# Edge-weight path reworked: exponential taken straight from the score row on ScalarE, clamp and adjacency mask moved after it on VectorE, chunk loops of both engines unrolled

A Trainium2 kernel in raw Bass, reviewed for correctness before it was run.

## The reference

~~~python
import numpy as np
import jax
import jax.numpy as jnp
def _softmax(x, axis=-1):
    return jax.nn.softmax(x, axis=axis)
def _gelu(x):
    return jax.nn.gelu(x, approximate=True)
def _silu(x):
    return jax.nn.silu(x)
def _sigmoid(x):
    return jax.nn.sigmoid(x)
def _layernorm(x, axis=-1, eps=1e-05):
    m = jnp.mean(x, axis=axis, keepdims=True)
    v = jnp.var(x, axis=axis, keepdims=True)
    return (x - m) / jnp.sqrt(v + eps)
def _scatter_add(tgt, idx, src, axis=0):
    return tgt.at[idx].add(src)
def _segment_sum(src, seg, n):
    return jax.ops.segment_sum(src, seg, n)
kernel_name = 'mk_adj_preln_d1_adj_r2_ff9b28'
def setup_inputs(seed: int=0):
    np.random.seed(seed)
    _w = jnp.asarray
    def _rec_inputs():
        import jax
        import jax.numpy as jnp
        _gk = jax.random.key(seed)
        x = -0.0005963 + 1.001 * jax.random.normal(jax.random.fold_in(_gk, 1), (2048, 256), jnp.float32)
        _w = (1.0 + jnp.arange(2048, dtype=jnp.float32)) ** (-0.5)
        _w = _w / _w.mean()
        _pij = jnp.clip(0.0078125 * _w[:, None] * _w[None, :], 0.0, 1.0)
        _a = jax.random.uniform(jax.random.fold_in(_gk, 2), (2048, 2048)) < _pij
        _af = _a.astype(jnp.float32)
        adj = _af
        return (x, adj)
    x, adj = _rec_inputs()
    def _L0_gnn_setup():
        import jax, jax.numpy as jnp
        import numpy as np
        N = 3072
        D_IN = 256
        D_OUT = 256
        DENSITY = 0.005
        key = jax.random.key(seed)
        ks = jax.random.split(key, 12)
        x = jax.random.normal(ks[0], (N, D_IN), dtype=jnp.float32)
        adj_a = (jax.random.uniform(ks[1], (N, N)) < DENSITY).astype(jnp.float32)
        adj_b = (jax.random.uniform(ks[2], (N, N)) < DENSITY).astype(jnp.float32)
        W_sa = jax.random.normal(ks[3], (D_IN, D_OUT), dtype=jnp.float32) * (1.414 / np.sqrt(D_IN + D_OUT))
        a_sa = jax.random.normal(ks[4], (1, 2 * D_OUT), dtype=jnp.float32) * (1.414 / np.sqrt(1 + 2 * D_OUT))
        stdv = 1.0 / np.sqrt(D_OUT)
        W_gcnb = jax.random.uniform(ks[5], (D_IN, D_OUT), minval=-stdv, maxval=stdv, dtype=jnp.float32)
        b_gcnb = jax.random.uniform(ks[6], (D_OUT,), minval=-stdv, maxval=stdv, dtype=jnp.float32)
        s = 1.0 / np.sqrt(2 * D_IN)
        Wa = jax.random.uniform(ks[7], (1, 2 * D_IN), minval=-s, maxval=s, dtype=jnp.float32)
        ba = jax.random.uniform(ks[8], (1,), minval=-s, maxval=s, dtype=jnp.float32)
        Wb = jax.random.uniform(ks[9], (1, 2 * D_IN), minval=-s, maxval=s, dtype=jnp.float32)
        bb = jax.random.uniform(ks[10], (1,), minval=-s, maxval=s, dtype=jnp.float32)
        return {'x': x, 'adj_a': adj_a, 'adj_b': adj_b, 'W_sa': W_sa, 'a_sa': a_sa, 'W_gcnb': W_gcnb, 'b_gcnb': b_gcnb, 'Wa': Wa, 'ba': ba, 'Wb': Wb, 'bb': bb}
    _L0_gnn_all = _L0_gnn_setup()
    _L0_gnn_in = {k: v for k, v in _L0_gnn_all.items() if k in ('W_sa', 'a_sa', 'W_gcnb', 'b_gcnb', 'Wa', 'ba', 'Wb', 'bb')}
    del _L0_gnn_all
    return {'x': x, 'adj': adj, 'L0_gnn_W_sa': _L0_gnn_in['W_sa'], 'L0_gnn_a_sa': _L0_gnn_in['a_sa'], 'L0_gnn_W_gcnb': _L0_gnn_in['W_gcnb'], 'L0_gnn_b_gcnb': _L0_gnn_in['b_gcnb'], 'L0_gnn_Wa': _L0_gnn_in['Wa'], 'L0_gnn_ba': _L0_gnn_in['ba'], 'L0_gnn_Wb': _L0_gnn_in['Wb'], 'L0_gnn_bb': _L0_gnn_in['bb']}
def reference(x, adj, L0_gnn_W_sa, L0_gnn_a_sa, L0_gnn_W_gcnb, L0_gnn_b_gcnb, L0_gnn_Wa, L0_gnn_ba, L0_gnn_Wb, L0_gnn_bb):
    import jax
    import jax.numpy as jnp
    def _L0_gnn_ref(x, adj_a, adj_b, W_sa, a_sa, W_gcnb, b_gcnb, Wa, ba, Wb, bb):
        import jax, jax.numpy as jnp
        import numpy as np
        N = 3072
        D_IN = 256
        D_OUT = 256
        DENSITY = 0.005
        type_sum_a = adj_a @ x
        type_sum_b = adj_b @ x
        attn_a = jax.nn.sigmoid(jnp.concatenate([type_sum_a, x], axis=1) @ Wa.T + ba)
        attn_b = jax.nn.sigmoid(jnp.concatenate([type_sum_b, x], axis=1) @ Wb.T + bb)
        h = x @ W_sa
        Hd = h.shape[1]
        s_left = h @ a_sa[0, :Hd]
        s_right = h @ a_sa[0, Hd:]
        scores = s_left[:, None] + s_right[None, :]
        e = jnp.where(adj_a != 0, jnp.exp(-jax.nn.leaky_relu(scores, 0.01)), 0.0)
        attn = e / (jnp.sum(e, axis=1, keepdims=True) + 1e-05)
        x_a = attn @ h
        x_b = adj_b @ (x @ W_gcnb) + b_gcnb
        return jax.nn.sigmoid(attn_a * x_a + attn_b * x_b)
    h = jnp.maximum(_layernorm(x, axis=-1), 0.0)
    x = x + _L0_gnn_ref(h, adj, adj, L0_gnn_W_sa, L0_gnn_a_sa, L0_gnn_W_gcnb, L0_gnn_b_gcnb, L0_gnn_Wa, L0_gnn_ba, L0_gnn_Wb, L0_gnn_bb)
    return x
_drawn_inputs = setup_inputs
def setup_inputs(seed=0):
    import zlib
    import numpy as np
    out = dict(_drawn_inputs(seed))
    spreads = {}
    factors = {'L0_gnn_W_sa': 2.942, 'L0_gnn_a_sa': 8.0, 'L0_gnn_b_gcnb': 23.426, 'L0_gnn_Wa': 4.262}
    for name, (base, spread) in spreads.items():
        noise = np.random.default_rng([zlib.crc32(name.encode()), seed]).standard_normal(out[name].shape)
        drawn = base * np.exp(spread * noise) if base else spread * noise
        out[name] = jnp.asarray(drawn.astype(out[name].dtype))
    for name, factor in factors.items():
        out[name] = (out[name] * factor).astype(out[name].dtype)
    return out
~~~

## The kernel before

This version passed the check below.

~~~python
from contextlib import ExitStack
import math
import concourse.bass as bass
from concourse import mybir
F32 = mybir.dt.float32
F16 = mybir.dt.float16
I32 = mybir.dt.int32
ALU = mybir.AluOpType
ACT = mybir.ActivationFunctionType
P = 128
N = 2048
D = 256
NT = N // P
KT = D // P
GT = 4
NG = NT // GT
CW = 256
NCH = N // CW
TPC = CW // P
NP = NT // 2
HALF = NP // 2
RING = 4
LAG = 2
BANK = 512
WB = 3
H0_SCALE = 2.0 ** 11
W_SCALE = 2.0 ** 5
PROD = H0_SCALE * W_SCALE
MV_SCALE = 2.0 ** 4
E_SCALE = 2.0 ** 15
FAR = 60000.0
LN_EPS = 1e-5
SUM_EPS = 1e-5
SLOPE = 0.01
MAGIC = float(0x5f3759df)
SL, SR, UA, UB, CA, CB = range(6)
NX = 6
C_AVEC, C_GATE, C_BAB, C_BIAS = 0, 4, 12, 14
C_WT = C_BIAS + D
C_END = C_WT + KT * D
def build(nc, x, adj_t, weights, consts, out):
    with ExitStack() as ctx:
        def sb(name, shape, dt):
            return ctx.enter_context(nc.sbuf_tensor(name, shape, dt))
        def sem(name):
            return ctx.enter_context(nc.semaphore(name))
        ps = ctx.enter_context(nc.psum_tensor("ps", [P, 8, BANK], F32))
        w_sb = sb("w_sb", [P, KT, 2, D], F32)
        c_sb = sb("c_sb", [P, C_END], F32)
        w_hi = sb("w_hi", [P, KT, 2, D], F16)
        w_lo = sb("w_lo", [P, KT, 2, D], F16)
        wx = sb("wx", [P, KT, NX], F32)
        wx_hi = sb("wx_hi", [P, KT, NX], F16)
        wx_lo = sb("wx_lo", [P, KT, NX], F16)
        ident = sb("ident", [P, P], F32)
        log_e = sb("log_e", [P, 1], F32)
        x_sb = sb("x_sb", [P, NT, D], F32)
        stats = sb("stats", [P, NT, 6], F32)
        mean_var = sb("mean_var", [P, NT, 2], F32)
        var_s = sb("var_s", [P, NT], F32)
        half_bits = sb("half_bits", [P, NT], F32)
        guess = sb("guess", [P, NT], F32)
        shift = sb("shift", [P, NT], F32)
        ratio = sb("ratio", [P, NT], F32)
        newton = sb("newton", [P, NT], F32)
        corr = sb("corr", [P, NT], F32)
        xn = sb("xn", [P, 2, GT, D], F32)
        h0t_hi = sb("h0t_hi", [P, KT, N], F16)
        h0t_lo = sb("h0t_lo", [P, KT, N], F16)
        mv_hi = sb("mv_hi", [P, NT, 2, D + 2], F16)
        mv_lo = sb("mv_lo", [P, NT, 2, D + 2], F16)
        exs = sb("exs", [P, NT, NX], F32)
        factor_r = sb("factor_r", [P, NT], F32)
        factor_l = sb("factor_l", [P, NT], F32)
        scale_a = sb("scale_a", [P, NT], F32)
        scale_b = sb("scale_b", [P, NT], F32)
        columns = sb("columns", [P, NT, 3], F32)
        eps_col = sb("eps_col", [P, NT], F32)
        gate_c = sb("gate_c", [P, NT, 2], F32)
        sl_row = sb("sl_row", [P, N], F32)
        adj16 = sb("adj16", [P, 2, NT, CW], F16)
        far = sb("far", [P, 2, 2 * HALF, CW], F16)
        e_raw = sb("e_raw", [P, RING, 2, CW], F32)
        e_hi = sb("e_hi", [P, NT, CW], F16)
        e_lo = sb("e_lo", [P, NT, CW], F16)
        gate_in = sb("gate_in", [P, 2, TPC, 2], F32)
        gate_t = sb("gate_t", [P, 2, TPC, 2], F32)
        gate_b = sb("gate_b", [P, 2, TPC], F32)
        den = sb("den", [P, 2, TPC], F32)
        rden = sb("rden", [P, 2, TPC], F32)
        weight_a = sb("weight_a", [P, 2, TPC], F32)
        part_b = sb("part_b", [P, TPC, D], F32)
        gated_b = sb("gated_b", [P, 2, TPC, D], F32)
        logit = sb("logit", [P, TPC, D], F32)
        res = sb("res", [P, 2, TPC, D], F32)
        w_landed = sem("w_landed")
        c_landed = sem("c_landed")
        x_landed = [sem(f"x_landed{g}") for g in range(NG)]
        adj_landed = [[sem(f"adj_landed{s}{h}") for h in range(2)] for s in range(2)]
        ident_ready = sem("ident_ready")
        consts_ready = sem("consts_ready")
        wl_product = sem("wl_product")
        wx_scaled = sem("wx_scaled")
        wx_high = sem("wx_high")
        wx_ready = sem("wx_ready")
        w_high = sem("w_high")
        w_ready = sem("w_ready")
        stats_done = sem("stats_done")
        moments_done = sem("moments_done")
        var_scaled = sem("var_scaled")
        bits_halved = sem("bits_halved")
        guess_ready = sem("guess_ready")
        shift_ready = sem("shift_ready")
        newton_step = sem("newton_step")
        corr_ready = sem("corr_ready")
        normed = sem("normed")
        last_normed = sem("last_normed")
        xh_ready = sem("xh_ready")
        turned = sem("turned")
        h0t_high = sem("h0t_high")
        h0t_ready = sem("h0t_ready")
        narrow_product = sem("narrow_product")
        exs_ready = sem("exs_ready")
        factors_done = sem("factors_done")
        scales_ready = sem("scales_ready")
        columns_scaled = sem("columns_scaled")
        columns_high = sem("columns_high")
        narrow_ready = sem("narrow_ready")
        sl_turned = sem("sl_turned")
        sl_ready = sem("sl_ready")
        wide_product = sem("wide_product")
        wide_high = sem("wide_high")
        wide_ready = sem("wide_ready")
        far_ready = sem("far_ready")
        z_done = sem("z_done")
        exp_done = sem("exp_done")
        e_high = sem("e_high")
        e_ready = sem("e_ready")
        pair_used = sem("pair_used")
        b_done = sem("b_done")
        last_tile_done = sem("last_tile_done")
        gate_arg = sem("gate_arg")
        b_read = sem("b_read")
        gate_tanh = sem("gate_tanh")
        gate_b_done = sem("gate_b_done")
        b_gated = sem("b_gated")
        den_done = sem("den_done")
        rden_done = sem("rden_done")
        weight_done = sem("weight_done")
        a_read = sem("a_read")
        tanh_done = sem("tanh_done")
        res_ready = sem("res_ready")
        res_free = [sem(f"res_free{s}") for s in range(2)]
        wt_sb = c_sb[:, C_WT:C_END].rearrange("p (k d) -> p k d", k=KT)
        def t_bank(g, k):
            return ps[:, 2 * (g % 2) + k, :]
        def wide_bank(t):
            return ps[:, 4 + t % WB, :].rearrange("p (m d) -> p m d", m=2)
        narrow_bank = ps[:, 7, 0:8 * NT].rearrange("p (t n) -> p t n", n=8)
        wl_bank = ps[:, 7, 8 * NT:8 * NT + 2 * KT].rearrange("p (k n) -> p k n", k=KT)
        def a_bank(s, q):
            return ps[:, 4 * s + q, 0:D + 1]
        def b_bank(s, q):
            return ps[:, 4 * s + TPC + q, 0:D + 2]
        last_halves = (slice(D // 2, D), slice(0, D // 2))
        last_banks = (4 + TPC - 1, TPC - 1)
        block = ctx.enter_context(nc.Block())
        @block.sync
        def _(sp):
            for g in range(NG):
                sp.dma_start(x_sb[:, g * GT:(g + 1) * GT, :], x[:, g * GT:(g + 1) * GT, :]).then_inc(x_landed[g], 16)
            with sp.Fori(0, NCH // 2 - 1) as r:
                for s in range(2):
                    c = r * 2 + s
                    sp.wait_ge(res_ready, c + 1)
                    sp.dma_start(out[:, bass.ds(c * TPC, TPC), :], res[:, s, :, :]).then_inc(res_free[s], 16)
            sp.wait_ge(res_ready, NCH - 1)
            sp.dma_start(out[:, NT - 2 * TPC:NT - TPC, :], res[:, 0, :, :]).then_inc(res_free[0], 16)
            sp.wait_ge(res_ready, NCH)
            sp.dma_start(out[:, NT - 2, :], res[:, 1, 0, :]).then_inc(res_free[1], 16)
            for k, cols in enumerate(last_halves):
                sp.wait_ge(res_ready, NCH + 1 + k)
                sp.dma_start(out[:, NT - 1, cols], res[:, 1, 1, cols]).then_inc(res_free[1], 16)
            sp.wait_ge(res_free[0], 16 + 16 * (NCH // 2))
            sp.wait_ge(res_free[1], 16 + 16 * (NCH // 2 + 2))
        @block.gpsimd
        def _(pool):
            def load_adj(s, c):
                for half in range(2):
                    js = slice(half * NT // 2, (half + 1) * NT // 2)
                    pool.dma_start(adj16[:, s, js, :], adj_t[bass.ds(c, 1), :, js, :])\
                        .then_inc(adj_landed[s][half], 16)
            def correct(g):
                ts = slice(g * GT, (g + 1) * GT)
                u, n, y = ratio[:, ts], newton[:, ts], corr[:, ts]
                step = g * 11
                pool.wait_ge(guess_ready, g + 1)
                pool.tensor_tensor(n, guess[:, ts], guess[:, ts], ALU.mult).then_inc(newton_step, 1)
                pool.wait_ge(newton_step, step + 1)
                pool.tensor_tensor(u, n, var_s[:, ts], ALU.mult).then_inc(newton_step, 1)
                pool.wait_ge(newton_step, step + 2)
                pool.tensor_scalar(y, u, -0.5, 1.5, ALU.mult, ALU.add).then_inc(newton_step, 1)
                for i in range(2):
                    step = g * 11 + 3 + 4 * i
                    pool.wait_ge(newton_step, step)
                    pool.tensor_tensor(n, y, y, ALU.mult).then_inc(newton_step, 1)
                    pool.wait_ge(newton_step, step + 1)
                    pool.tensor_tensor(n, n, u, ALU.mult).then_inc(newton_step, 1)
                    pool.wait_ge(newton_step, step + 2)
                    pool.tensor_scalar(n, n, -0.5, 1.5, ALU.mult, ALU.add).then_inc(newton_step, 1)
                    pool.wait_ge(newton_step, step + 3)
                    pool.tensor_tensor(y, y, n, ALU.mult).then_inc(newton_step, 1)
                pool.wait_ge(newton_step, g * 11 + 11)
                pool.tensor_scalar(scale_b[:, ts], y, MV_SCALE / PROD, None, ALU.mult).then_inc(corr_ready, 1)
            pool.memset(ident[:, :], 0.0).then_inc(ident_ready, 1)
            pool.wait_ge(ident_ready, 1)
            pool.affine_select(out=ident[:, :], in_=ident[:, :], compare_op=ALU.not_equal, fill=1.0,
                               base=0, pattern=[[-1, P]], channel_multiplier=1).then_inc(ident_ready, 1)
            pool.wait_ge(c_landed, 16)
            pool.tensor_scalar(wx[:, :, UA:UA + 4], c_sb[:, C_GATE:C_GATE + 4 * KT].rearrange("p (k n) -> p k n", k=KT),
                               W_SCALE, None, ALU.mult).then_inc(wx_scaled, 1)
            pool.wait_ge(wx_scaled, 2)
            pool.tensor_copy(wx_hi[:, :, :], wx[:, :, :]).then_inc(wx_high, 1)
            pool.wait_ge(wx_high, 1)
            pool.tensor_tensor(wx_lo[:, :, :], wx[:, :, :], wx_hi[:, :, :], ALU.subtract).then_inc(wx_ready, 1)
            correct(0)
            correct(1)
            pool.wait_ge(x_landed[NG - 1], 16)
            load_adj(0, 0)
            correct(2)
            load_adj(1, 1)
            correct(3)
            pool.wait_ge(factors_done, NG)
            pool.tensor_scalar(columns[:, :, 0], factor_r[:, :], MV_SCALE, None, ALU.mult)
            pool.tensor_scalar(columns[:, :, 1:3], exs[:, :, UA:UA + 2], MV_SCALE, None, ALU.mult).then_inc(columns_scaled, 1)
            pool.tensor_scalar(eps_col[:, :], factor_l[:, :], SUM_EPS * E_SCALE * MV_SCALE, None, ALU.mult)
            for m in range(2):
                pool.tensor_scalar(gate_c[:, :, m], exs[:, :, CA + m], c_sb[:, C_BAB + m:C_BAB + m + 1], None, ALU.add)
            pool.wait_ge(columns_scaled, 1)
            pool.tensor_copy(mv_hi[:, :, 0, D], columns[:, :, 0])
            pool.tensor_copy(mv_hi[:, :, 1, D:D + 2], columns[:, :, 1:3]).then_inc(columns_high, 1)
            pool.wait_ge(columns_high, 1)
            pool.tensor_tensor(mv_lo[:, :, 0, D], columns[:, :, 0], mv_hi[:, :, 0, D], ALU.subtract)
            pool.tensor_tensor(mv_lo[:, :, 1, D:D + 2], columns[:, :, 1:3], mv_hi[:, :, 1, D:D + 2], ALU.subtract)\
                .then_inc(narrow_ready, 1)
            for g in range(NG):
                if g < NG - 1:
                    pool.wait_ge(normed, (g + 1) * GT)
                else:
                    pool.wait_ge(last_normed, GT)
                xs = x_sb[:, g * GT:(g + 1) * GT, :]
                pool.tensor_scalar(xs, xs, 0.5, None, ALU.add).then_inc(xh_ready, 1)
            with pool.Fori(0, NCH // 2 - 1) as r:
                for s in range(2):
                    c = r * 2 + s
                    pool.wait_ge(b_done, (c + 1) * TPC)
                    pool.wait_ge(far_ready, (c + 1) * 2)
                    load_adj(s, c + 2)
        def dve_far(dve, c, s, half, landed):
            dve.wait_ge(adj_landed[s][half], landed)
            if not isinstance(c, int) or c >= 1:
                dve.wait_ge(z_done, c * NP - NP + (half + 1) * HALF)
            js = slice(half * 2 * HALF, (half + 1) * 2 * HALF)
            dve.tensor_scalar(far[:, half, :, :], adj16[:, s, js, :], -FAR, FAR, ALU.mult, ALU.add)\
                .then_inc(far_ready, 1)
        def dve_z(dve, c, p):
            if not isinstance(c, int) or c * NP + p >= RING:
                dve.wait_ge(e_ready, c * NP + p - RING + 1)
            for u in range(2):
                j = 2 * p + u
                ins = dve.scalar_tensor_tensor(out=e_raw[:, p % RING, u, :], in0=sl_row[:, bass.ds(c * CW, CW)],
                                               scalar=exs[:, j, SR:SR + 1], in1=far[:, p // HALF, j % (2 * HALF), :],
                                               op0=ALU.add, op1=ALU.max)
            ins.then_inc(z_done, 1)
        def act_exp(act, p, n):
            act.wait_ge(z_done, n + 1)
            act.activation(e_raw[:, p % RING, :, :], e_raw[:, p % RING, :, :], ACT.Exp,
                           bias=log_e[:, 0:1], scale=SLOPE - 1.0).then_inc(exp_done, 1)
        def act_high(act, p, n):
            if not isinstance(n, int) or n >= NP:
                act.wait_ge(pair_used, n - NP + 1)
            act.wait_ge(exp_done, n + 1)
            act.activation(e_hi[:, 2 * p:2 * p + 2, :], e_raw[:, p % RING, :, :], ACT.Copy).then_inc(e_high, 1)
        def dve_low(dve, p, n):
            dve.wait_ge(e_high, n + 1)
            dve.tensor_tensor(e_lo[:, 2 * p:2 * p + 2, :], e_raw[:, p % RING, :, :],
                              e_hi[:, 2 * p:2 * p + 2, :], ALU.subtract).then_inc(e_ready, 1)
        def dve_part_b(dve, c, s):
            dve.wait_ge(b_done, c * TPC + TPC)
            bank = ps[:, 4 * s + TPC:4 * s + 2 * TPC, :]
            dve.scalar_tensor_tensor(out=gate_in[:, s, :, :], in0=bank[:, :, D:D + 2], scalar=1.0 / MV_SCALE,
                                     in1=gate_c[:, bass.ds(c * TPC, TPC), :], op0=ALU.mult, op1=ALU.add).then_inc(gate_arg, 1)
            if not isinstance(c, int) or c >= 1:
                dve.wait_ge(b_gated, c * TPC)
            bias = c_sb[:, C_BIAS:C_BIAS + D].rearrange("p (o d) -> p o d", o=1).broadcast_to([P, TPC, D])
            dve.scalar_tensor_tensor(out=part_b[:, :, :], in0=bank[:, :, 0:D], scalar=1.0 / MV_SCALE,
                                     in1=bias, op0=ALU.mult, op1=ALU.add).then_inc(b_read, 1)
        def act_gates(act, c, s):
            act.wait_ge(gate_arg, c + 1)
            act.activation(gate_t[:, s, :, :], gate_in[:, s, :, :], ACT.Tanh, scale=0.5).then_inc(gate_tanh, 1)
        def dve_gate_b(dve, c, s):
            dve.wait_ge(gate_tanh, c + 1)
            dve.tensor_scalar(gate_b[:, s, :], gate_t[:, s, :, 1], 1.0, None, ALU.add).then_inc(gate_b_done, 1)
        def act_gated_b(act, c, s):
            act.wait_ge(b_read, c + 2)
            act.wait_ge(gate_b_done, c + 1)
            for q in range(TPC):
                act.activation(gated_b[:, s, q, :], part_b[:, q, :], ACT.Copy, scale=gate_b[:, s, q:q + 1]).then_inc(b_gated, 1)
        def dve_den(dve, c, s, q, nq, n):
            if nq == TPC:
                dve.wait_ge(pair_used, (c + 1) * NP)
            else:
                dve.wait_ge(last_tile_done, q + 1)
            dve.tensor_tensor(den[:, s, q:q + nq], ps[:, 4 * s + q:4 * s + q + nq, D], eps_col[:, bass.ds(c * TPC + q, nq)],
                              ALU.add).then_inc(den_done, 1)
        def dve_rden(dve, s, q, nq, n):
            dve.wait_ge(den_done, n + 1)
            dve.reciprocal(rden[:, s, q:q + nq], den[:, s, q:q + nq]).then_inc(rden_done, 1)
        def dve_weight_a(dve, c, s, q, nq, n):
            dve.wait_ge(rden_done, n + 1)
            dve.wait_ge(gate_tanh, c + 1)
            dve.scalar_tensor_tensor(out=weight_a[:, s, q:q + nq], in0=gate_t[:, s, q:q + nq, 0], scalar=1.0,
                                     in1=rden[:, s, q:q + nq], op0=ALU.add, op1=ALU.mult).then_inc(weight_done, 1)
        def dve_logit(dve, c, s, q, nq, n):
            dve.wait_ge(weight_done, n + 1)
            for qq in range(q, q + nq):
                dve.wait_ge(b_gated, c * TPC + qq + 1)
                ins = dve.scalar_tensor_tensor(out=logit[:, qq, :], in0=a_bank(s, qq)[:, 0:D], scalar=weight_a[:, s, qq:qq + 1],
                                               in1=gated_b[:, s, qq, :], op0=ALU.mult, op1=ALU.add)
            ins.then_inc(a_read, 1)
        def dve_logit_half(dve, bank, cols, done):
            dve.wait_ge(weight_done, NCH + 1)
            dve.wait_ge(b_gated, NT)
            dve.wait_ge(last_tile_done, done)
            dve.scalar_tensor_tensor(out=logit[:, TPC - 1, cols], in0=bank[:, cols], scalar=weight_a[:, 1, TPC - 1:TPC],
                                     in1=gated_b[:, 1, TPC - 1, cols], op0=ALU.mult, op1=ALU.add).then_inc(a_read, 1)
        def act_tanh(act, q, nq, n, cols=slice(0, D)):
            act.wait_ge(a_read, n + 2)
            act.activation(logit[:, q:q + nq, cols], logit[:, q:q + nq, cols], ACT.Tanh, scale=0.25).then_inc(tanh_done, 1)
        def dve_result(dve, c, s, q, nq, n, stores, cols=slice(0, D)):
            dve.wait_ge(tanh_done, n + 1)
            dve.wait_ge(res_free[s], 16 * stores + 16)
            dve.scalar_tensor_tensor(out=res[:, s, q:q + nq, cols], in0=logit[:, q:q + nq, cols], scalar=0.5,
                                     in1=x_sb[:, bass.ds(c * TPC + q, nq), cols], op0=ALU.mult, op1=ALU.add).then_inc(res_ready, 1)
        @block.scalar
        def _(act):
            act.dma_start(c_sb[:, :], consts).then_inc(c_landed, 16)
            act.dma_start(w_sb[:, :, :, :], weights).then_inc(w_landed, 16)
            def norm(g):
                act.wait_ge(shift_ready, g + 1)
                if g >= 2:
                    act.wait_ge(turned, g - 1)
                for t in range(g * GT, (g + 1) * GT):
                    act.activation(xn[:, g % 2, t % GT, :], x_sb[:, t, :], ACT.Identity, bias=shift[:, t:t + 1],
                                   scale=guess[:, t:t + 1]).then_inc(normed, 1)
            def relu_high(g):
                act.wait_ge(turned, g + 1)
                for k in range(KT):
                    act.activation(h0t_hi[:, k, g * GT * P:(g + 1) * GT * P], t_bank(g, k), ACT.Relu).then_inc(h0t_high, 1)
            def factors(g):
                ts = slice(g * GT, (g + 1) * GT)
                act.wait_ge(exs_ready, g + 1)
                act.activation(factor_r[:, ts], exs[:, ts, SR], ACT.Exp, scale=-SLOPE)
                act.activation(factor_l[:, ts], exs[:, ts, SL], ACT.Exp, scale=SLOPE).then_inc(factors_done, 1)
            def wide_highs(g, half):
                act.wait_ge(scales_ready, g + 1)
                for t in range(g * GT + 2 * half, g * GT + 2 * half + 2):
                    act.wait_ge(wide_product, t + 1)
                    act.activation(mv_hi[:, t, 0, 0:D], wide_bank(t)[:, 0, :], ACT.Copy, scale=scale_a[:, t:t + 1])
                    act.activation(mv_hi[:, t, 1, 0:D], wide_bank(t)[:, 1, :], ACT.Copy, scale=scale_b[:, t:t + 1])\
                        .then_inc(wide_high, 1)
            def sl_rows(first, last, bank):
                cols = slice(first * CW, (last + 1) * CW)
                act.wait_ge(sl_turned, last + 1)
                act.activation(sl_row[:, cols], bank, ACT.Copy).then_inc(sl_ready, 1)
            def chunk0_w(p):
                act_exp(act, p, p)
                if p:
                    act_high(act, p - 1, p - 1)
            norm(0)
            act.wait_ge(wl_product, 1)
            act.activation(wx[:, :, 0:2], wl_bank, ACT.Copy, scale=W_SCALE).then_inc(wx_scaled, 1)
            act.wait_ge(w_landed, 16)
            for k in range(KT):
                act.activation(w_hi[:, k, :, :], w_sb[:, k, :, :], ACT.Copy, scale=W_SCALE).then_inc(w_high, 1)
            relu_high(0)
            norm(1)
            relu_high(1)
            factors(0)
            norm(2)
            act.wait_ge(consts_ready, 1)
            wide_highs(0, 0)
            factors(1)
            wide_highs(0, 1)
            relu_high(2)
            wide_highs(1, 0)
            factors(2)
            sl_rows(0, 0, ps[:, 0, 0:CW])
            wide_highs(1, 1)
            chunk0_w(0)
            relu_high(3)
            wide_highs(2, 0)
            chunk0_w(1)
            factors(3)
            wide_highs(2, 1)
            chunk0_w(2)
            wide_highs(3, 0)
            chunk0_w(3)
            sl_rows(1, 1, ps[:, 0, CW:2 * CW])
            for b in range(1, NCH // 2):
                sl_rows(2 * b, 2 * b + 1, ps[:, b, :])
            wide_highs(3, 1)
            for p in range(4, NP):
                chunk0_w(p)
            def step(c, s, whole):
                for p in range(NP):
                    n = c * NP + p
                    act_exp(act, p, n)
                    act_high(act, (p - 1) % NP, n - 1)
                    if p == 1:
                        act_gates(act, c - 1, 1 - s)
                    if p == 4:
                        act_gated_b(act, c - 1, 1 - s)
                    if whole and p == 5:
                        act_tanh(act, 0, TPC, c - 2)
            step(1, 1, False)
            with act.Fori(0, NCH // 2 - 1) as r:
                for s in range(2):
                    step(r * 2 + s + 2, s, True)
            act_high(act, NP - 1, NCH * NP - 1)
            act_tanh(act, 0, TPC, NCH - 2)
            act_gates(act, NCH - 1, 1)
            act_gated_b(act, NCH - 1, 1)
            act_tanh(act, 0, 1, NCH - 1)
            for k, cols in enumerate(last_halves):
                act_tanh(act, 1, 1, NCH + k, cols)
        @block.vector
        def _(dve):
            for s in range(2):
                dve.engine_nop().then_inc(res_free[s], 16)
            dve.memset(log_e[:, :], math.log(E_SCALE)).then_inc(consts_ready, 1)
            def moments(g):
                dve.wait_ge(x_landed[g], 16)
                for t in range(g * GT, (g + 1) * GT):
                    dve.bn_stats(stats[:, t, :], x_sb[:, t, :]).then_inc(stats_done, 1)
                for t in range(g * GT, (g + 1) * GT):
                    dve.wait_ge(stats_done, t + 1)
                    dve.bn_aggr(mean_var[:, t, :], stats[:, t, :]).then_inc(moments_done, 1)
            def guesses(g):
                ts = slice(g * GT, (g + 1) * GT)
                dve.wait_ge(moments_done, (g + 1) * GT)
                dve.tensor_scalar(var_s[:, ts], mean_var[:, ts, 1], LN_EPS, H0_SCALE ** -2, ALU.add, ALU.mult).then_inc(var_scaled, 1)
                dve.wait_ge(var_scaled, g + 1)
                dve.tensor_scalar(half_bits[:, ts].bitcast(I32), var_s[:, ts].bitcast(I32), 1, None,
                                  ALU.logical_shift_right).then_inc(bits_halved, 1)
                dve.wait_ge(bits_halved, g + 1)
                dve.tensor_scalar(guess[:, ts].bitcast(I32), half_bits[:, ts].bitcast(I32), -1.0, MAGIC,
                                  ALU.mult, ALU.add).then_inc(guess_ready, 1)
                dve.wait_ge(guess_ready, g + 1)
                dve.scalar_tensor_tensor(out=shift[:, ts], in0=mean_var[:, ts, 0], scalar=-1.0, in1=guess[:, ts],
                                         op0=ALU.mult, op1=ALU.mult).then_inc(shift_ready, 1)
            def norm_last():
                dve.wait_ge(shift_ready, NG)
                dve.wait_ge(turned, NG - 2)
                for t in range(NT - GT, NT):
                    dve.tensor_scalar(xn[:, (NG - 1) % 2, t % GT, :], x_sb[:, t, :], guess[:, t:t + 1], shift[:, t:t + 1],
                                      ALU.mult, ALU.add).then_inc(last_normed, 1)
            def relu_low(g):
                for k in range(KT):
                    cols = slice(g * GT * P, (g + 1) * GT * P)
                    dve.wait_ge(h0t_high, g * KT + k + 1)
                    dve.scalar_tensor_tensor(out=h0t_lo[:, k, cols], in0=t_bank(g, k), scalar=0.0,
                                             in1=h0t_hi[:, k, cols], op0=ALU.max, op1=ALU.subtract).then_inc(h0t_ready, 1)
            def narrow_results(g):
                ts = slice(g * GT, (g + 1) * GT)
                dve.wait_ge(narrow_product, g + 1)
                dve.wait_ge(corr_ready, g + 1)
                cb = corr[:, ts].rearrange("p (t o) -> p t o", o=1).broadcast_to([P, GT, NX])
                dve.scalar_tensor_tensor(out=exs[:, ts, :], in0=narrow_bank[:, ts, 0:NX], scalar=1.0 / PROD, in1=cb,
                                         op0=ALU.mult, op1=ALU.mult).then_inc(exs_ready, 1)
            def row_scales(g):
                ts = slice(g * GT, (g + 1) * GT)
                dve.wait_ge(factors_done, g + 1)
                dve.tensor_tensor(scale_a[:, ts], factor_r[:, ts], scale_b[:, ts], ALU.mult).then_inc(scales_ready, 1)
            def wide_lows(g, half):
                dve.wait_ge(scales_ready, g + 1)
                for t in range(g * GT + 2 * half, g * GT + 2 * half + 2):
                    dve.wait_ge(wide_high, t + 1)
                    dve.scalar_tensor_tensor(out=mv_lo[:, t, 0, 0:D], in0=wide_bank(t)[:, 0, :], scalar=scale_a[:, t:t + 1],
                                             in1=mv_hi[:, t, 0, 0:D], op0=ALU.mult, op1=ALU.subtract)
                    dve.scalar_tensor_tensor(out=mv_lo[:, t, 1, 0:D], in0=wide_bank(t)[:, 1, :], scalar=scale_b[:, t:t + 1],
                                             in1=mv_hi[:, t, 1, 0:D], op0=ALU.mult, op1=ALU.subtract).then_inc(wide_ready, 1)
            def chunk0_w(p):
                if p % HALF == 0:
                    dve_far(dve, 0, 0, p // HALF, 16)
                    dve.wait_ge(far_ready, p // HALF + 1)
                if p == 0:
                    dve.wait_ge(sl_ready, 1)
                dve.wait_ge(exs_ready, 2 * p // GT + 1)
                dve_z(dve, 0, p)
                if p >= LAG:
                    dve_low(dve, p - LAG, p - LAG)
            moments(0)
            guesses(0)
            moments(1)
            guesses(1)
            for k in range(KT):
                dve.wait_ge(w_high, k + 1)
                dve.scalar_tensor_tensor(out=w_lo[:, k, :, :], in0=w_sb[:, k, :, :], scalar=W_SCALE,
                                         in1=w_hi[:, k, :, :], op0=ALU.mult, op1=ALU.subtract).then_inc(w_ready, 1)
            relu_low(0)
            moments(2)
            narrow_results(0)
            guesses(2)
            row_scales(0)
            relu_low(1)
            moments(3)
            guesses(3)
            wide_lows(0, 0)
            narrow_results(1)
            wide_lows(0, 1)
            row_scales(1)
            relu_low(2)
            norm_last()
            wide_lows(1, 0)
            narrow_results(2)
            chunk0_w(0)
            wide_lows(1, 1)
            row_scales(2)
            relu_low(3)
            chunk0_w(1)
            wide_lows(2, 0)
            narrow_results(3)
            chunk0_w(2)
            wide_lows(2, 1)
            row_scales(3)
            chunk0_w(3)
            wide_lows(3, 0)
            chunk0_w(4)
            wide_lows(3, 1)
            for p in range(5, NP):
                chunk0_w(p)
            def step(c, s, landed, whole, stores):
                for p in range(NP):
                    if p % HALF == 0:
                        dve_far(dve, c, s, p // HALF, landed)
                        dve.wait_ge(far_ready, c * 2 + p // HALF + 1)
                    dve_z(dve, c, p)
                    dve_low(dve, (p - LAG) % NP, c * NP + p - LAG)
                    if p == 0:
                        dve_part_b(dve, c - 1, 1 - s)
                    if p == 2:
                        dve_gate_b(dve, c - 1, 1 - s)
                    if whole and p == 0:
                        dve_den(dve, c - 2, s, 0, TPC, c - 2)
                    if whole and p == 1:
                        dve_rden(dve, s, 0, TPC, c - 2)
                    if whole and p == 2:
                        dve_weight_a(dve, c - 2, s, 0, TPC, c - 2)
                    if whole and p == 3:
                        dve_logit(dve, c - 2, s, 0, TPC, c - 2)
                    if whole and p == 6:
                        dve_result(dve, c - 2, s, 0, TPC, c - 2, stores)
            dve.wait_ge(wide_ready, NT)
            dve.engine_nop().then_inc(a_read, 1)
            dve.engine_nop().then_inc(b_read, 1)
            dve.wait_ge(sl_ready, 1 + NCH // 2)
            dve.wait_ge(narrow_ready, 1)
            step(1, 1, 16, False, 0)
            dve.wait_ge(xh_ready, NG)
            with dve.Fori(0, NCH // 2 - 1) as r:
                for s in range(2):
                    step(r * 2 + s + 2, s, r * 16 + 32, True, r)
            for p in range(NP - LAG, NP):
                dve_low(dve, p, NCH * NP - NP + p)
            last = NCH - 1
            dve_den(dve, last - 1, 0, 0, TPC, last - 1)
            dve_rden(dve, 0, 0, TPC, last - 1)
            dve_weight_a(dve, last - 1, 0, 0, TPC, last - 1)
            dve_logit(dve, last - 1, 0, 0, TPC, last - 1)
            dve_part_b(dve, last, 1)
            dve_result(dve, last - 1, 0, 0, TPC, last - 1, NCH // 2 - 1)
            dve_gate_b(dve, last, 1)
            dve_den(dve, last, 1, 0, 1, last)
            dve_rden(dve, 1, 0, 1, last)
            dve_weight_a(dve, last, 1, 0, 1, last)
            dve_logit(dve, last, 1, 0, 1, last)
            dve_result(dve, last, 1, 0, 1, last, NCH // 2 - 1)
            dve_den(dve, last, 1, 1, 1, last + 1)
            dve_rden(dve, 1, 1, 1, last + 1)
            dve_weight_a(dve, last, 1, 1, 1, last + 1)
            for k, cols in enumerate(last_halves):
                dve_logit_half(dve, ps[:, last_banks[k], :], cols, 2 + k)
                dve_result(dve, last, 1, 1, 1, last + 1 + k, NCH // 2 - 1, cols)
        @block.tensor
        def _(pe):
            pe.wait_ge(c_landed, 16)
            for k in range(KT):
                for m in range(KT):
                    ins = pe.matmul(wl_bank[:, k, :], wt_sb[:, m, k * P:(k + 1) * P],
                                    c_sb[:, C_AVEC + 2 * m:C_AVEC + 2 * m + 2], start=(m == 0), stop=(m == KT - 1))
            ins.then_inc(wl_product, 1)
            three = [(k, a, b) for k in range(KT) for a, b in ((0, 0), (0, 1), (1, 0))]
            h0t = (h0t_hi, h0t_lo)
            def turn(g):
                if g >= 2:
                    pe.wait_ge(h0t_ready, (g - 1) * KT)
                for t in range(GT):
                    if g < NG - 1:
                        pe.wait_ge(normed, g * GT + t + 1)
                    else:
                        pe.wait_ge(last_normed, t + 1)
                    for k in range(KT):
                        ins = pe.transpose(t_bank(g, k)[:, t * P:(t + 1) * P], xn[:, g % 2, t, k * P:(k + 1) * P], ident[:, :])
                ins.then_inc(turned, 1)
            def narrow(g):
                pe.wait_ge(h0t_ready, (g + 1) * KT)
                if g:
                    pe.wait_ge(exs_ready, g)
                for t in range(g * GT, (g + 1) * GT):
                    for i, (k, a, b) in enumerate(three):
                        ins = pe.matmul(narrow_bank[:, t, 0:NX], h0t[a][:, k, t * P:(t + 1) * P],
                                        (wx_hi, wx_lo)[b][:, k, :], start=(i == 0), stop=(i == len(three) - 1))
                ins.then_inc(narrow_product, 1)
            def sl_rows(c):
                bank = ps[:, c // 2, (c % 2) * CW:(c % 2 + 1) * CW]
                pe.wait_ge(exs_ready, c * TPC // GT + 1)
                pe.wait_ge(h0t_ready, (NG if c else 3) * KT)
                if c == 1:
                    pe.wait_ge(sl_ready, 1)
                for q in range(TPC):
                    ins = pe.transpose(bank[:, q * P:(q + 1) * P], exs[:, c * TPC + q, SL:SL + 1].broadcast_to([P, P]),
                                       ident[:, :])
                ins.then_inc(sl_turned, 1)
            def wide(g, half):
                for t in range(g * GT + 2 * half, g * GT + 2 * half + 2):
                    if t >= WB:
                        pe.wait_ge(wide_ready, t - WB + 1)
                    for i, (k, a, b) in enumerate(three):
                        ins = pe.matmul(wide_bank(t), h0t[a][:, k, t * P:(t + 1) * P],
                                        (w_hi, w_lo)[b][:, k, :, :], start=(i == 0), stop=(i == len(three) - 1))
                    ins.then_inc(wide_product, 1)
            pe.wait_ge(ident_ready, 2)
            turn(0)
            turn(1)
            pe.wait_ge(wx_ready, 1)
            narrow(0)
            pe.wait_ge(w_ready, KT)
            wide(0, 0)
            narrow(1)
            wide(0, 1)
            turn(2)
            wide(1, 0)
            narrow(2)
            sl_rows(0)
            wide(1, 1)
            turn(3)
            wide(2, 0)
            narrow(3)
            wide(2, 1)
            wide(3, 0)
            for c in range(1, NCH):
                sl_rows(c)
            wide(3, 1)
            pe.wait_ge(sl_ready, 1 + NCH // 2)
            pe.wait_ge(narrow_ready, 1)
            def adj_products(c, s, q):
                for j in range(NT):
                    if isinstance(c, int) and c == 0 and q == 0:
                        pe.wait_ge(wide_ready, j + 1)
                    cols = slice(q * P, (q + 1) * P)
                    pe.matmul(b_bank(s, q), adj16[:, s, j, cols], mv_hi[:, j, 1, :], start=(j == 0), stop=False)
                    ins = pe.matmul(b_bank(s, q), adj16[:, s, j, cols], mv_lo[:, j, 1, :], start=False, stop=(j == NT - 1))
                ins.then_inc(b_done, 1)
            def w_products(s, q, j):
                cols = slice(q * P, (q + 1) * P)
                pe.matmul(a_bank(s, q), e_hi[:, j, cols], mv_lo[:, j, 0, 0:D + 1], start=(j == 0), stop=False)
                pe.matmul(a_bank(s, q), e_hi[:, j, cols], mv_hi[:, j, 0, 0:D + 1], start=False, stop=False)
                return pe.matmul(a_bank(s, q), e_lo[:, j, cols], mv_hi[:, j, 0, 0:D + 1], start=False, stop=(j == NT - 1))
            def chunk(c, s, landed):
                if not isinstance(c, int) or c >= 1:
                    pe.wait_ge(b_read, c)
                for half in range(2):
                    pe.wait_ge(adj_landed[s][half], landed)
                for q in range(TPC):
                    adj_products(c, s, q)
                if not isinstance(c, int) or c >= 1:
                    pe.wait_ge(a_read, c)
                if isinstance(c, int) and c == NCH - 1:
                    for j in range(NT):
                        if j % 2 == 0:
                            pe.wait_ge(e_ready, c * NP + j // 2 + 1)
                        ins = w_products(s, 0, j)
                    ins.then_inc(last_tile_done, 1)
                    for k, cols in enumerate(last_halves):
                        if k == 1:
                            pe.wait_ge(a_read, NCH)
                            width = D // 2
                        else:
                            width = D // 2 + 1
                        cols = slice(cols.start, cols.start + width)
                        bank = ps[:, last_banks[k], cols]
                        for j in range(NT):
                            i1 = slice(P, 2 * P)
                            pe.matmul(bank, e_hi[:, j, i1], mv_lo[:, j, 0, cols], start=(j == 0), stop=False)
                            pe.matmul(bank, e_hi[:, j, i1], mv_hi[:, j, 0, cols], start=False, stop=False)
                            ins = pe.matmul(bank, e_lo[:, j, i1], mv_hi[:, j, 0, cols], start=False, stop=(j == NT - 1))
                        ins.then_inc(last_tile_done, 1)
                    return
                for j in range(NT):
                    if j % 2 == 0:
                        pe.wait_ge(e_ready, c * NP + j // 2 + 1)
                    for q in range(TPC):
                        ins = w_products(s, q, j)
                    if j % 2 == 1:
                        ins.then_inc(pair_used, 1)
            chunk(0, 0, 16)
            with pe.Fori(0, NCH // 2 - 1) as r:
                chunk(r * 2 + 1, 1, r * 16 + 16)
                chunk(r * 2 + 2, 0, r * 16 + 32)
            chunk(NCH - 1, 1, 16 * NCH // 2)
def kernel(x, adj, L0_gnn_W_sa, L0_gnn_a_sa, L0_gnn_W_gcnb, L0_gnn_b_gcnb, L0_gnn_Wa, L0_gnn_ba, L0_gnn_Wb, L0_gnn_bb):
    import numpy as np
    import concourse.bacc as bacc
    from concourse.bass_utils import run_bass_kernel_spmd
    x, adj, w_sa, a_sa, w_g, b_g, w_a, b_a, w_b, b_b = (np.asarray(a) for a in (
        x, adj, L0_gnn_W_sa, L0_gnn_a_sa, L0_gnn_W_gcnb, L0_gnn_b_gcnb, L0_gnn_Wa, L0_gnn_ba, L0_gnn_Wb, L0_gnn_bb))
    weights = np.stack([w_sa, w_g]).reshape(2, KT, P, D).transpose(2, 1, 0, 3)
    wt = w_sa.T.reshape(KT, P, D).transpose(1, 0, 2).reshape(P, KT * D)
    a_vec = a_sa.reshape(2, KT, P).transpose(2, 1, 0).reshape(P, 2 * KT)
    halves = np.stack([w_a.reshape(2, D)[0], w_b.reshape(2, D)[0], w_a.reshape(2, D)[1], w_b.reshape(2, D)[1]])
    gates = halves.reshape(4, KT, P).transpose(2, 1, 0).reshape(P, 4 * KT)
    rows = [np.broadcast_to(v.reshape(1, -1), (P, v.size)) for v in (b_a, b_b, b_g)]
    consts = np.concatenate([a_vec, gates, *rows, wt], axis=1)
    x_l = x.reshape(NT, P, D).transpose(1, 0, 2)
    adj_t = adj.reshape(NCH, CW, NT, P).transpose(0, 3, 2, 1)
    arrays = {"x": x_l, "adj_t": adj_t, "weights": weights, "consts": consts}
    arrays = {f"in_{k}": np.ascontiguousarray(v) for k, v in arrays.items()}
    nc = bacc.Bacc("TRN2", target_bir_lowering=False, num_devices=1)
    args = [nc.dram_tensor(k, v.shape, mybir.dt.from_np(v.dtype), kind="ExternalInput").ap() for k, v in arrays.items()]
    out = nc.dram_tensor("out", (P, NT, D), F32, kind="ExternalOutput").ap()
    build(nc, *args, out)
    got = run_bass_kernel_spmd(nc, [arrays], core_ids=[0])
    return np.asarray(got.results[0]["out"]).transpose(1, 0, 2).reshape(N, D)
~~~

## The change

The change takes work off VectorE in the attention-weight pipeline. It drops the `far` mask tile and the VectorE score build. ScalarE now computes the exponential directly from `sl_row`, with a per-source bias column `exp_bias` that holds the scaled right score plus log E. One VectorE pass per pair then applies the leaky-ReLU branch as a minimum with `E_SCALE` and multiplies by the adjacency. The chunk loops on ScalarE and VectorE become Python loops so that offsets and wait values are constants.

~~~diff
--- before.py
+++ after.py
@@ -27,9 +27,8 @@
 W_SCALE = 2.0 ** 5
 PROD = H0_SCALE * W_SCALE
 MV_SCALE = 2.0 ** 4
 E_SCALE = 2.0 ** 15
-FAR = 60000.0
 LN_EPS = 1e-5
 SUM_EPS = 1e-5
 SLOPE = 0.01
 MAGIC = float(0x5f3759df)
@@ -52,9 +51,8 @@
         wx = sb("wx", [P, KT, NX], F32)
         wx_hi = sb("wx_hi", [P, KT, NX], F16)
         wx_lo = sb("wx_lo", [P, KT, NX], F16)
         ident = sb("ident", [P, P], F32)
-        log_e = sb("log_e", [P, 1], F32)
         x_sb = sb("x_sb", [P, NT, D], F32)
         stats = sb("stats", [P, NT, 6], F32)
         mean_var = sb("mean_var", [P, NT, 2], F32)
         var_s = sb("var_s", [P, NT], F32)
@@ -75,12 +73,12 @@
         scale_a = sb("scale_a", [P, NT], F32)
         scale_b = sb("scale_b", [P, NT], F32)
         columns = sb("columns", [P, NT, 3], F32)
         eps_col = sb("eps_col", [P, NT], F32)
+        exp_bias = sb("exp_bias", [P, NT], F32)
         gate_c = sb("gate_c", [P, NT, 2], F32)
         sl_row = sb("sl_row", [P, N], F32)
         adj16 = sb("adj16", [P, 2, NT, CW], F16)
-        far = sb("far", [P, 2, 2 * HALF, CW], F16)
         e_raw = sb("e_raw", [P, RING, 2, CW], F32)
         e_hi = sb("e_hi", [P, NT, CW], F16)
         e_lo = sb("e_lo", [P, NT, CW], F16)
         gate_in = sb("gate_in", [P, 2, TPC, 2], F32)
@@ -97,9 +95,8 @@
         c_landed = sem("c_landed")
         x_landed = [sem(f"x_landed{g}") for g in range(NG)]
         adj_landed = [[sem(f"adj_landed{s}{h}") for h in range(2)] for s in range(2)]
         ident_ready = sem("ident_ready")
-        consts_ready = sem("consts_ready")
         wl_product = sem("wl_product")
         wx_scaled = sem("wx_scaled")
         wx_high = sem("wx_high")
         wx_ready = sem("wx_ready")
@@ -130,11 +127,11 @@
         sl_ready = sem("sl_ready")
         wide_product = sem("wide_product")
         wide_high = sem("wide_high")
         wide_ready = sem("wide_ready")
-        far_ready = sem("far_ready")
-        z_done = sem("z_done")
+        bias_ready = sem("bias_ready")
         exp_done = sem("exp_done")
+        masked = sem("masked")
         e_high = sem("e_high")
         e_ready = sem("e_ready")
         pair_used = sem("pair_used")
         b_done = sem("b_done")
@@ -253,34 +250,28 @@
             with pool.Fori(0, NCH // 2 - 1) as r:
                 for s in range(2):
                     c = r * 2 + s
                     pool.wait_ge(b_done, (c + 1) * TPC)
-                    pool.wait_ge(far_ready, (c + 1) * 2)
+                    pool.wait_ge(masked, (c + 1) * NP)
                     load_adj(s, c + 2)
-        def dve_far(dve, c, s, half, landed):
-            dve.wait_ge(adj_landed[s][half], landed)
-            if not isinstance(c, int) or c >= 1:
-                dve.wait_ge(z_done, c * NP - NP + (half + 1) * HALF)
-            js = slice(half * 2 * HALF, (half + 1) * 2 * HALF)
-            dve.tensor_scalar(far[:, half, :, :], adj16[:, s, js, :], -FAR, FAR, ALU.mult, ALU.add)\
-                .then_inc(far_ready, 1)
-        def dve_z(dve, c, p):
-            if not isinstance(c, int) or c * NP + p >= RING:
-                dve.wait_ge(e_ready, c * NP + p - RING + 1)
+        def act_exp(act, c, p):
+            if c * NP + p >= RING:
+                act.wait_ge(e_ready, c * NP + p - RING + 1)
             for u in range(2):
                 j = 2 * p + u
-                ins = dve.scalar_tensor_tensor(out=e_raw[:, p % RING, u, :], in0=sl_row[:, bass.ds(c * CW, CW)],
-                                               scalar=exs[:, j, SR:SR + 1], in1=far[:, p // HALF, j % (2 * HALF), :],
-                                               op0=ALU.add, op1=ALU.max)
-            ins.then_inc(z_done, 1)
-        def act_exp(act, p, n):
-            act.wait_ge(z_done, n + 1)
-            act.activation(e_raw[:, p % RING, :, :], e_raw[:, p % RING, :, :], ACT.Exp,
-                           bias=log_e[:, 0:1], scale=SLOPE - 1.0).then_inc(exp_done, 1)
+                ins = act.activation(e_raw[:, p % RING, u, :], sl_row[:, bass.ds(c * CW, CW)], ACT.Exp,
+                                     bias=exp_bias[:, j:j + 1], scale=SLOPE - 1.0)
+            ins.then_inc(exp_done, 1)
+        def dve_mask(dve, c, s, p, landed):
+            dve.wait_ge(exp_done, c * NP + p + 1)
+            if p % HALF == 0:
+                dve.wait_ge(adj_landed[s][p // HALF], landed)
+            dve.scalar_tensor_tensor(out=e_raw[:, p % RING, :, :], in0=e_raw[:, p % RING, :, :], scalar=E_SCALE,
+                                     in1=adj16[:, s, 2 * p:2 * p + 2, :], op0=ALU.min, op1=ALU.mult).then_inc(masked, 1)
         def act_high(act, p, n):
-            if not isinstance(n, int) or n >= NP:
+            if n >= NP:
                 act.wait_ge(pair_used, n - NP + 1)
-            act.wait_ge(exp_done, n + 1)
+            act.wait_ge(masked, n + 1)
             act.activation(e_hi[:, 2 * p:2 * p + 2, :], e_raw[:, p % RING, :, :], ACT.Copy).then_inc(e_high, 1)
         def dve_low(dve, p, n):
             dve.wait_ge(e_high, n + 1)
             dve.tensor_tensor(e_lo[:, 2 * p:2 * p + 2, :], e_raw[:, p % RING, :, :],
@@ -373,9 +364,12 @@
                 cols = slice(first * CW, (last + 1) * CW)
                 act.wait_ge(sl_turned, last + 1)
                 act.activation(sl_row[:, cols], bank, ACT.Copy).then_inc(sl_ready, 1)
             def chunk0_w(p):
-                act_exp(act, p, p)
+                if p == 0:
+                    act.wait_ge(sl_ready, 1)
+                act.wait_ge(bias_ready, 2 * p // GT + 1)
+                act_exp(act, 0, p)
                 if p:
                     act_high(act, p - 1, p - 1)
             norm(0)
             act.wait_ge(wl_product, 1)
@@ -387,9 +381,8 @@
             norm(1)
             relu_high(1)
             factors(0)
             norm(2)
-            act.wait_ge(consts_ready, 1)
             wide_highs(0, 0)
             factors(1)
             wide_highs(0, 1)
             relu_high(2)
@@ -414,20 +407,20 @@
                 chunk0_w(p)
             def step(c, s, whole):
                 for p in range(NP):
                     n = c * NP + p
-                    act_exp(act, p, n)
+                    act_exp(act, c, p)
                     act_high(act, (p - 1) % NP, n - 1)
                     if p == 1:
                         act_gates(act, c - 1, 1 - s)
                     if p == 4:
                         act_gated_b(act, c - 1, 1 - s)
                     if whole and p == 5:
                         act_tanh(act, 0, TPC, c - 2)
+            act.wait_ge(sl_ready, 1 + NCH // 2)
             step(1, 1, False)
-            with act.Fori(0, NCH // 2 - 1) as r:
-                for s in range(2):
-                    step(r * 2 + s + 2, s, True)
+            for c in range(2, NCH):
+                step(c, c % 2, True)
             act_high(act, NP - 1, NCH * NP - 1)
             act_tanh(act, 0, TPC, NCH - 2)
             act_gates(act, NCH - 1, 1)
             act_gated_b(act, NCH - 1, 1)
@@ -437,9 +430,8 @@
         @block.vector
         def _(dve):
             for s in range(2):
                 dve.engine_nop().then_inc(res_free[s], 16)
-            dve.memset(log_e[:, :], math.log(E_SCALE)).then_inc(consts_ready, 1)
             def moments(g):
                 dve.wait_ge(x_landed[g], 16)
                 for t in range(g * GT, (g + 1) * GT):
                     dve.bn_stats(stats[:, t, :], x_sb[:, t, :]).then_inc(stats_done, 1)
@@ -479,8 +471,11 @@
                 dve.scalar_tensor_tensor(out=exs[:, ts, :], in0=narrow_bank[:, ts, 0:NX], scalar=1.0 / PROD, in1=cb,
                                          op0=ALU.mult, op1=ALU.mult).then_inc(exs_ready, 1)
             def row_scales(g):
                 ts = slice(g * GT, (g + 1) * GT)
+                dve.wait_ge(exs_ready, g + 1)
+                dve.tensor_scalar(exp_bias[:, ts], exs[:, ts, SR], SLOPE - 1.0, math.log(E_SCALE),
+                                  ALU.mult, ALU.add).then_inc(bias_ready, 1)
                 dve.wait_ge(factors_done, g + 1)
                 dve.tensor_tensor(scale_a[:, ts], factor_r[:, ts], scale_b[:, ts], ALU.mult).then_inc(scales_ready, 1)
             def wide_lows(g, half):
                 dve.wait_ge(scales_ready, g + 1)
@@ -490,15 +485,9 @@
                                              in1=mv_hi[:, t, 0, 0:D], op0=ALU.mult, op1=ALU.subtract)
                     dve.scalar_tensor_tensor(out=mv_lo[:, t, 1, 0:D], in0=wide_bank(t)[:, 1, :], scalar=scale_b[:, t:t + 1],
                                              in1=mv_hi[:, t, 1, 0:D], op0=ALU.mult, op1=ALU.subtract).then_inc(wide_ready, 1)
             def chunk0_w(p):
-                if p % HALF == 0:
-                    dve_far(dve, 0, 0, p // HALF, 16)
-                    dve.wait_ge(far_ready, p // HALF + 1)
-                if p == 0:
-                    dve.wait_ge(sl_ready, 1)
-                dve.wait_ge(exs_ready, 2 * p // GT + 1)
-                dve_z(dve, 0, p)
+                dve_mask(dve, 0, 0, p, 16)
                 if p >= LAG:
                     dve_low(dve, p - LAG, p - LAG)
             moments(0)
             guesses(0)
@@ -541,12 +530,9 @@
             for p in range(5, NP):
                 chunk0_w(p)
             def step(c, s, landed, whole, stores):
                 for p in range(NP):
-                    if p % HALF == 0:
-                        dve_far(dve, c, s, p // HALF, landed)
-                        dve.wait_ge(far_ready, c * 2 + p // HALF + 1)
-                    dve_z(dve, c, p)
+                    dve_mask(dve, c, s, p, landed)
                     dve_low(dve, (p - LAG) % NP, c * NP + p - LAG)
                     if p == 0:
                         dve_part_b(dve, c - 1, 1 - s)
                     if p == 2:
@@ -567,11 +553,10 @@
             dve.wait_ge(sl_ready, 1 + NCH // 2)
             dve.wait_ge(narrow_ready, 1)
             step(1, 1, 16, False, 0)
             dve.wait_ge(xh_ready, NG)
-            with dve.Fori(0, NCH // 2 - 1) as r:
-                for s in range(2):
-                    step(r * 2 + s + 2, s, r * 16 + 32, True, r)
+            for c in range(2, NCH):
+                step(c, c % 2, 16 * (c // 2 + 1), True, c // 2 - 1)
             for p in range(NP - LAG, NP):
                 dve_low(dve, p, NCH * NP - NP + p)
             last = NCH - 1
             dve_den(dve, last - 1, 0, 0, TPC, last - 1)
~~~

## The check

The check is the build for the chip, then a run in the instruction-level simulator with its race detector on. The run must end, and the outputs must be finite and agree with the reference within bounds. The ways it can end:

A. it passes
B. a data race: two accesses to the same memory (SBUF, PSUM or DRAM) that nothing orders, a PSUM bank conflict among them
C. a semaphore race: a wait that different increments can meet, or an increment or clear that is not ordered with a wait and can change what the wait sees
D. deadlock or hang: instructions wait on each other for ever, whether the build finds the cycle, the simulator stops, or the run times out
E. NaN or inf turns up in an output or on the way
F. wrong values: finite, but they differ from the reference by more than the check allows
G. a read of memory that was never written or still holds another tile's data, or an access out of bounds
H. the build refuses the kernel: no space, an operand or instruction that the hardware rules do not allow, or a check of the builder such as low-precision accumulation
I. the chip stops the program with an error

## The review, before the run

**Algebra.** The old form was E·exp(-0.99·max(z,0)), with non-edges pushed to 60000. The new form is min(E·exp(-0.99·z), E)·adj. The two are equal in real arithmetic. `E_SCALE` = 32768 fits fp16, so `e_hi` cannot overflow.

**e_raw ring (4 slots, NP = 8).**
- ScalarE writes a slot after `act.wait_ge(e_ready, c * NP + p - RING + 1)`, so `dve_low` of pair n-4 has finished. That `dve_low` had itself waited for `e_high`.
- `dve_mask` waits for `exp_done` n+1, and `act_high` waits for `masked` n+1.
- `dve_low` waits for `e_high`, which follows the mask. All orderings are closed.
- `exp_done` sits on the second of two in-order activations, the same form as `wide_highs`.

**exp_bias and sl_row.**
- `row_scales(g)` waits for `exs_ready` and increments `bias_ready` once per group. Pair p reads group p//2 and waits for `2 * p // GT + 1`. At p = 7 this is 4, which is also the total.
- `sl_ready` reaches 5 = `1 + NCH // 2`, and ScalarE waits for it before chunk 1. Chunk 0 needs only the first copy.

**Adjacency slots.**
- Pool reloads after `b_done` and `masked >= (c+1)*NP`, so every mask read of the slot is complete.
- The unrolled landed value `16 * (c // 2 + 1)` equals the old `r * 16 + 32`, and `c // 2 - 1` equals r.
- The half wait at p = 0 and p = 4 matches tiles 0–7 and 8–15.

**Deadlock in chunk 0.** VectorE now waits for ScalarE's exponential.
- The first mask needs ScalarE to pass `wide_highs(1, 1)`. That needs PE tiles 6 and 7, hence `wide_ready` 4 and 5. `wide_lows(1, 0)` has already given 6.
- Mask 1 needs `wide_highs(2, 0)`, which needs `scales_ready` 3 and `wide_ready` 7. `row_scales(2)` and `wide_lows(1, 1)` precede it.
- Masks 2, 3 and 4 need `wide_ready` up to 9, 11 and 13. The count is 10, 12 and 14 by then.

**Deadlock in steady state.** Exponential n needs low n-4, done two VectorE steps earlier. `act_high(n-1)` needs mask n-1, done one step earlier. The gate, gated-b, logit and tanh positions still hold. No cycle found.

**Shapes, build and PSUM.** The mask instruction has [P, 2, CW] operands in fp32 and fp16, a mix the old code also used. No removed semaphore or tile is still referenced. SBUF use falls, and PSUM accesses keep their guards.

**Range of the exponential: the least trusted place.** The old kernel applied `ALU.max` before `ACT.Exp`, so the argument never exceeded log E ≈ 10.4. The new `act_exp` has no bound on its argument, which is -0.99·(sl+sr) + 10.4. fp32 exp overflows above about 88.7, that is for z below about -79.

The score spread follows from the inputs:
- `W_sa` has std 0.0625·2.942 ≈ 0.184 and `a_sa` has std 0.0624·8 ≈ 0.499.
- Each entry of W·a then has std √256·0.184·0.499 ≈ 1.47.
- ReLU of a normalised row has variance about 0.34 per element. Each side score therefore has std √(256·0.34)·1.47 ≈ 13.7 over nodes.
- The common offset of each side has std about 9.4, depending on the draw.

All 2048×2048 pairs are exponentiated, edges or not. The lowest pair is min(sl)+min(sr), each about 3.4 sigma down, so about -93 plus a joint offset with std about 13. Passing -79 is the likely case. The argument there is about 102, so ScalarE writes +inf into `e_raw`.

The following `ALU.min` with 32768 turns inf into 32768, and multiplying by 0 gives 0. The final output would therefore still be finite and correct. The infinity exists only as a stored intermediate of the activation, so a finiteness check on instruction results stops there. The kernel passes only if intermediates are not checked or if the drawn offset is favourable.

**Accuracy.** The fused scale and bias round at about 4e-6 absolute for arguments near 50. This is harmless.

Chances: A 0.34, B 0.03, C 0.01, D 0.03, E 0.53, F 0.03, G 0.01, H 0.01, I 0.01.

Forecast: E

## The result

The version produced NaN or inf.

~~~text
NonfiniteError: dt.float32@sl_row_set:[[2048, 128], [1, 256]]_acted has 1 nonfinite elements, 0.0030517578125%
~~~

## Why

**The fault.** The change moved the bound on the exponential's argument from before the exponential to after it. The old `dve_z` wrote a score already limited from below, through `op0=ALU.add, op1=ALU.max` against `far`, which is 0 on an edge and 60000 elsewhere. The activation then computed Exp with `scale=SLOPE - 1.0` and a bias of log E, so its argument could not exceed log 32768, about 10.4.

The new `act_exp` feeds ScalarE the raw row, `sl_row[:, bass.ds(c * CW, CW)]`, with `bias=exp_bias[:, j:j + 1], scale=SLOPE - 1.0`. `exp_bias` is built as `exs[:, ts, SR], SLOPE - 1.0, math.log(E_SCALE)`. The argument is therefore -0.99·(sl + sr) + 10.4, with no upper bound. The largest fp32 number is about e^88.7, so the result leaves fp32 once sl + sr falls below about -79. The bound now stands in `dve_mask` as `op0=ALU.min`, which runs only after ScalarE has stored its result.

**How the message comes about.** The message appears to name an activation result whose input is `sl_row`, with pattern `[[2048, 128], [1, 256]]`: 128 partitions and 256 columns. Among the activations, only `act_exp` reads `sl_row`. The copy in `sl_rows` writes that tensor and reads a PSUM bank. One of 128·256 = 32768 elements is 0.0030517578125 %, so the count belongs to one such instruction, for one source tile j and one chunk.

The single element also separates overflow from bad input. Column i of `sl_row` holds the same score in every partition, because it is the transpose of a column broadcast to 128. With the negative scale, a NaN or -inf there would make all 128 partitions of that column non-finite. A NaN or +inf entry of `exp_bias` would do so for all 256 columns of its partition. One element alone means that both of its operands are finite and only their combination is too large, so the value is +inf from one pair of nodes with a very negative score sum.

The inputs make such a pair plausible. `L0_gnn_W_sa` and `L0_gnn_a_sa` are multiplied by 2.942 and 8.0, which gives each side's score an estimated spread of about 14 over nodes. Every pair is exponentiated, edge or not.

**Repair.** None is shown. One that the evidence supports is to bound the score before the exponential again. For example, ScalarE could write `e_raw` as Relu of `sl_row` with bias `exs[:, j, SR:SR + 1]`. After a semaphore wait on that write, it would take Exp in place with a constant bias of log E, as the old kernel did. `dve_mask` would stay as it is, with its minimum now almost idle. This costs one more ScalarE pass. Not run.

It would cure the cause: with z at least 0 the argument is at most 10.4. Clamping sl and sr separately would not be exact, since a very negative sl can meet a large positive sr. Lowering `E_SCALE` only moves the threshold by about the change in its logarithm.

The loop unrolling, the `masked` and `bias_ready` semaphores and the adjacency waits have nothing to do with the message. The removal of `far` does, in that the maximum against it was the bound.

**Not settled.** The message gives neither the offset nor j, so the chunk and the pair are unknown. It does not tell inf from NaN by itself; the argument above does. The run stopped there, so it does not show how many other pairs overflow, or whether the rest of the kernel would have agreed with the reference.

## On a chip

Probably only the checker objects: if the chip stores +inf, the minimum in `dve_mask` should turn it into 32768, which is the right weight on an edge, and the multiplication by 0 removes it elsewhere. This rests on the code's arithmetic. The skill page "ScalarE: Activation LUTs" says that `exp` overflows far positive and gives the result for an infinite input, but nothing shown gives the value stored for a large finite argument, or what VectorE's minimum does with inf.

## The review in hindsight

The review was right in both letter and place. The deciding step was comparing where the bound sits: "The old kernel applied `ALU.max` before `ACT.Exp`, so the argument never exceeded log E ≈ 10.4. The new `act_exp` has no bound on its argument".

It then turned that into numbers, z below about -79 for overflow. It estimated the score spread from the input factors and noted that all pairs are exponentiated, not only edges. It also saw that the later `ALU.min` would hide the infinity from the output, and that the stored intermediate would still stop a check that looks at instruction results.

The estimate could not be certain, because the common offset depends on the drawn weights, and the review said so. The one bad element in the reported instruction fits its picture of a rare extreme pair.

## What to carry to other kernels

When a clamp or mask is moved from before an exponential to after it, bound the exponential's argument anew from the inputs' spread, over every element computed, including those that the mask will discard. Equality in real arithmetic does not cover the stored intermediate, and here the check rejected one non-finite element of an activation result. The number of bad elements helps to find the cause: one element of a sum of a row and a per-partition bias points to overflow of the combination, while a NaN operand would spoil a whole row or column.
